# A change to a kernel

A Trainium2 kernel in raw Bass for eight cores. Each change is traced through the code before it is run; then its result is given, and at the end why.

## The inputs

From the reference program:

~~~python
kernel_name = 'mk_decoder_preln_d1_seqx_r4_e43b97'
~~~

The reference program's inputs, by name, type and shape, before any split over the cores:

~~~text
x: float32 [16, 112, 512]
ctx_2048: float32 [16, 375, 512]
mask_BxS2_ik0: int32 [16, 375]
L0_attn_Wq: float32 [512, 512]
L0_attn_Wk: float32 [512, 512]
L0_attn_Wv: float32 [512, 512]
L0_attn_Wo: float32 [512, 512]
L0_attn_Wdown: float32 [32, 32]
L0_attn_Wup: float32 [32, 32]
L0_xattn_Wq: float32 [512, 512]
L0_xattn_bq: float32 [512]
L0_xattn_Wk: float32 [512, 512]
L0_xattn_bk: float32 [512]
L0_xattn_Wv: float32 [512, 512]
L0_xattn_bv: float32 [512]
L0_xattn_Wo: float32 [512, 512]
L0_xattn_bo: float32 [512]
L0_xattn_ln_gamma: float32 [512]
L0_xattn_ln_beta: float32 [512]
L0_xattn_residual_scale: float32 []
L0_ffn_W1: float32 [2048, 512]
L0_ffn_W2: float32 [512, 2048]
L0_ffn_W3: float32 [2048, 512]
~~~

## The kernel

This version passes the check below. Parts that the changes do not touch are left out, as marked.

~~~python
import math
from contextlib import ExitStack
import concourse.bass as bass
from concourse import mybir
F32 = mybir.dt.float32
F32R = mybir.dt.float32r
I32 = mybir.dt.int32
ALU = mybir.AluOpType
ACT = mybir.ActivationFunctionType
AX_X = mybir.AxisListType.X
CORES = 8
B, T, D = 16, 112, 512
NB = B // CORES
S = 375
H, DH = 16, 32
F = 2048
P = 128
KC = D // P
HQ = P // DH
PT = NB * T
QT = HQ * T
KT = 3
KP = S // KT
SE = S + 1
EPS = 1e-5
SCALE = float(DH) ** -0.5
CLIP = 50.0
TOP, BOTTOM = math.exp(CLIP), math.exp(-CLIP)
HC = 256
CHUNKS = F // HC
FT = F // P
HSCALE = float(F) ** -0.5
W2T = 4
PIECES = FT // W2T
UNITS = NB * KC
TS = 4
HSLOTS = 6
GROUP = FT // 2
FFN_STEPS = [("rows", 0), ("rows", 1), ("turn", 0), ("rows", 2), ("turn", 1), ("had", 0), ("had", 1), ("rows", 3), ("turn", 2),
# ... lines 40 to 42 left out
HIDDEN_ORDER = [f for step, n in FFN_STEPS for f in ((2 * n, 2 * n + 1) if step == "turn" else (n,) if step == "up" else ())]
FFN_SPLITS = {("had", 1): "g0", ("had", 3): "g1", ("had", 7): "f6", ("had", 8): "f7", ("had", 12): "g2", ("had", 14): "g3"}
FFN_SPLITS_LO = {("had", 1): "g0", ("up", 8): "g1", ("up", 10): "f6", ("up", 11): "f7", ("up", 14): "g2", ("down", 0): "g3"}
FLY_AFTER = {("up", 9): (3, 4), ("up", 11): (7, 4), ("up", 12): (7, 8), ("up", 15): (11, 4)}
GROUP_AFTER = {("up", 13): 0}
CROSS_SPLITS = {0: ("f1", (0,)), 1: ("f1", (1,)), 2: ("f2", (0,)), 4: ("f2", (1,))}
SLOT = {"wk": 0, "wq": 1, "wv": 2, "ctx0": 0, "xk": 4, "ctx1": 1, "xv": 5, "wo": 3, "xq": 4, "xo": 0,
        "f0": 3, "f1": 1, "f2": 5, "f3": 4, "f4": 2, "f5": 0, "g0": 3, "g1": 1, "f6": 5, "f7": 4, "g2": 2, "g3": 0}
SPLITS = list(SLOT)
STAGED = [n for n in SPLITS if n not in ("wv", "ctx0")]
def on_pool(name, half):
    return name[0] in "fg" and half == 1
def hi_count(name, half):
    return 2 * SPLITS.index(name) + half + 1
def lo_count(name, half):
    done = [(n, h) for n in SPLITS for h in range(2) if on_pool(n, h) == on_pool(name, half)]
    return done.index((name, half)) + 1
def f32(ap):
    return ap.bitcast(F32)
def three_pass(pe, out, w, m, start, stop):
    pe.matmul(out, w[0], m[0], start=start, stop=False)
    pe.matmul(out, w[0], m[1], start=False, stop=False)
    return pe.matmul(out, w[1], m[0], start=False, stop=stop)
def both(pair, *index):
    return [part[index] for part in pair]
SEMS = ("zeroed kbd_zeroed consts_done w2_step rows_ready rsilu_done rhf_done turned ident_in diag_in had_in small_in wide_in bo_in "
        "stats_done aggr_done veps_done rstd_done xn_done xt_ready xt_hi_done xt_lo_done "
        "folds_ready folds_done had_done split_hi split_lo pool_lo "
        "k_ready kbd_hi_done kbd_lo_done q_ready qraw_done qf_ready q_hi_done q_lo_done v_ready v_done "
        "ck_ready ck_done cv_ready cv_done "
        "sc_ready mx_done bias_done exp_done rtotal_done norm_done pt_ready pt_done av_ready oraw_done "
        "of_ready ot_hi_done ot_lo_done y1_ready x1_done "
# ... lines 75 to 78 left out
def build(nc, dram):
    with ExitStack() as scope:
        home = {}
        cursor = [nc.sbuf_base]
        def sb(name, shape, dt=F32):
            home[name] = -(-cursor[0] // 32) * 32
            cursor[0] = home[name] + 4 * math.prod(shape[1:])
            return nc.alloc_sbuf_tensor_at(name, shape, dt, offset=home[name])
        def over(name, first, shape, dt=F32):
            return nc.alloc_sbuf_tensor_at(name, shape, dt, offset=home[first])
        def sem(name):
            return scope.enter_context(nc.semaphore(name))
        s = {n: sem(n) for n in SEMS}
        x_in = [sem(f"x_in_{j}") for j in range(NB)]
        arrived = {(n, h): sem(f"in_{n}_{h}") for n in SPLITS for h in range(2)}
        slots = [[sb(f"slot{n}_{part}", [P, KC * D], F32R) for part in ("hi", "lo")] for n in range(6)]
        raw = [sb(f"raw{n}", [P, KC * D]) for n in range(2)]
        x = sb("x", [T, NB, D])
        xn_rows = sb("xn", [P, NB * D])
        xn = xn_rows[0:T, :].rearrange("t (j d) -> t j d", j=NB)
        xt = [sb(f"xt_{part}", [P, KC, PT], F32R) for part in ("hi", "lo")]
        bd = [sb(f"bd_{part}", [P, KC, NB, HQ, T], F32R) for part in ("hi", "lo")]
        hs = [sb(f"hs_{part}", [P, KC * SE], F32R) for part in ("hi", "lo")]
        keys = over("keys", "hs_hi", [P, NB * KC * SE])
        cross = over("cross", "bd_hi", [P, KC * PT + 2 * NB * QT])
        k2 = keys[:].rearrange("p (j c s) -> p j c s", j=NB, c=KC)
        q2 = cross[:, 0:KC * PT].rearrange("p (c n) -> p c n", c=KC)
        work = sb("work", [P, 7680])
        ident = sb("ident", [P, P])
        had = sb("had", [P, P], F32R)
# ... lines 109 to 121 left out
        mx, bias = sb("mx", [T, KC, HQ]), sb("bias", [T, KC, HQ])
        total, rtotal = sb("total", [T, 2, HQ]), sb("rtotal", [T, 2, HQ])
        fence = sb("fence", [1, 1])
        bank = [scope.enter_context(nc.psum_tensor(f"bank{n}", [P, 512], F32)) for n in range(8)]
        down_bd, up_bd, had_raw = work[:, 0:P], work[:, P:2 * P], work[:, 2 * P:3 * P]
# ... lines 127 to 130 left out
        pt = work[0:T, 1920:1920 + 2 * QT].rearrange("t (b n) -> t b n", b=2)
# ... lines 132 to 139 left out
        at = FT * PT - NB * TS * HC
        rows_h = work[0:T, at:at + NB * TS * HC].rearrange("t (i n) -> t i n", n=HC)
        hsplit = [part[:, 0:HSLOTS * PT].rearrange("p (b t) -> p b t", b=HSLOTS) for part in hs]
        hid = [part[:].rearrange("p c j h t -> p (c j h t)").rearrange("p (f t) -> p f t", f=FT) for part in bd]
        def weight(name):
            return [part[:].rearrange("p (c d) -> p c d", c=KC) for part in slots[SLOT[name]]]
        def context(n):
            return [part[:, 0:KC * SE].rearrange("p (c s) -> p c s", c=KC) for part in slots[SLOT[f"ctx{n}"]]]
        QUERY_BANK = (4, 5, 6, 7)
        def out_bank(j, pair):
            return bank[4 + 2 * j + pair]
        GATE_BANK, UP_BANK = (2, 3), (0, 1)
# ... lines 152 to 154 left out
        def source(name):
            return {"wv": wv_raw, "ctx0": ctx0_raw}.get(name) if name in ("wv", "ctx0") else raw[STAGED.index(name) % 2][:]
# ... lines 157 to 163 left out
            return [src] + [part[:, r] for part in slots[SLOT[name]]]
        def slot_free(eng, name):
            for sem_name, value in {
                    "ctx0": (("k_ready", 2),), "ctx1": (("q_ready", 2),), "xq": (("ck_ready", 8),), "xo": (("cv_ready", 3),),
                    "f0": (("y1_ready", 2),), "f1": (("cv_ready", 6),), "f2": (("cv_ready", 6),), "f3": (("cq_ready", KC),),
                    "f4": (("x1_done", 1),), "f5": (("y2_ready", 2),), "g0": (("rows_ready", TS + 1),), "g1": (("rows_ready", TS + 2),),
                    "f6": (("rows_ready", TS + 3),), "f7": (("rows_ready", TS + 4),), "g2": (("up_ready", 2),), "g3": (("up_ready", 4),),
            }.get(name, ()):
                eng.wait_ge(s[sem_name], value)
        GROUP_STEPS = 2 * (2 * 2 + 1)
# ... lines 174 to 177 left out
        def _(sp):
            def load(name):
                before = STAGED[STAGED.index(name) - 2] if name in STAGED[2:] else None
                for half in range(2):
                    if before and before[0] == "g" and half == 1:
                        sp.wait_ge(s["w2_step"], 2 * int(before[1]) + 2)
                    elif before:
                        for h in range(2) if before[:3] == "ctx" or name[:3] == "ctx" else (half,):
                            sp.wait_ge(s["pool_lo" if on_pool(before, h) else "split_lo"], lo_count(before, h))
                    if name[:3] == "ctx":
                        n = KC * S // 2
                        dst = source(name)[:, half * n:(half + 1) * n]
                    elif name == "xo":
                        src = dram[name].rearrange("(h r) (m n) -> r h m n", h=HQ, m=KC)
                        dst = source(name).rearrange("p (h n) -> p h n", h=HQ)
                        hs_ = slice(2 * half, 2 * half + 2)
                        for mt in range(KC):
                            sp.dma_start(dst[DH * mt:DH * (mt + 1), hs_], src[:, hs_, mt]).then_inc(arrived[name, half], 16)
                        continue
                    else:
                        n = KC * D // 2
                        dst = source(name)[:, half * n:(half + 1) * n]
                    sp.dma_start(dst, dram[name][:, half * n:(half + 1) * n]).then_inc(arrived[name, half], 16)
            for j in range(NB):
                sp.dma_start(x[:, j], dram["x"][:, j]).then_inc(x_in[j], 16)
            sp.dma_start(ident[:], dram["ident"]).then_inc(s["ident_in"], 16)
            load("wk")
            load("wq")
            sp.wait_ge(s["zeroed"], 2)
            for g in range(HQ):
                r = slice(DH * g, DH * g + DH)
                sp.dma_start(down_bd[r, r], dram["wdown_t"]).then_inc(s["diag_in"], 16)
                sp.dma_start(up_bd[r, r], dram["wup"]).then_inc(s["diag_in"], 16)
            load("wv")
            load("ctx0")
            for dst, name in ((bq[:], "bq"), (bk[:], "bk"), (mask[:], "mask")):
                sp.dma_start(dst, dram[name]).then_inc(s["small_in"], 16)
            sp.dma_start(rs[:], dram["rs"].to_broadcast([P, 1])).then_inc(s["small_in"], 16)
            load("xk")
            sp.dma_start(had_raw, dram["had"]).then_inc(s["had_in"], 16)
            sp.dma_start(gamma, dram["gamma"].to_broadcast([T, D])).then_inc(s["wide_in"], 16)
            sp.dma_start(beta, dram["beta"].to_broadcast([T, D])).then_inc(s["wide_in"], 16)
            sp.dma_start(bv[:], dram["bv"].to_broadcast([KP, D])).then_inc(s["wide_in"], 16)
            for name in STAGED[3:]:
                load(name)
                if name == "xo":
                    sp.wait_ge(s["split_lo"], lo_count("ctx0", 1))
                    sp.dma_start(bo_row, dram["bo"]).then_inc(s["bo_in"], 16)
            for j in range(NB):
                sp.wait_ge(s["out_ready"], j + 1)
                sp.dma_start(dram["out"][j], x[:, j]).then_inc(s["out_done"], 16)
            sp.wait_ge(s["out_done"], 16 * NB)
        @block.gpsimd
        def _(pool):
            inverted = [0]
            def inverse_deviation(r, rows_):
                c = slice(rows_[0], rows_[-1] + 1)
                inverted[0] += 1
                pool.wait_ge(s["aggr_done"], NB * r + rows_[-1] + 1)
                pool.tensor_tensor(veps[:, c], mv[:, c, 1], eps[0:T, c], ALU.add).then_inc(s["veps_done"], 1)
                pool.wait_ge(s["veps_done"], inverted[0])
                pool.tensor_tensor(rstd[:, c], veps[:, c], minus_half[0:T, c], ALU.pow).then_inc(s["rstd_done"], 1)
            def normalise(u):
                pool.wait_ge(s["rtotal_done"], u + 1)
                pool.tensor_tensor(e[:, u % 2], e[:, u % 2], rtotal[:, u % 2].unsqueeze(2).to_broadcast([T, HQ, T]),
                                   ALU.mult).then_inc(s["norm_done"], 1)
# ... lines 244 to 252 left out
            def split_lo(name, parts=(0, 1)):
                pool.wait_ge(s["split_hi"], hi_count(name, 1))
                n = KC * D // 4
                r = slice(parts[0] * n, (parts[-1] + 1) * n)
                src, hi, lo = (a[:, r] for a in halves(name, 1))
                last = pool.tensor_tensor(lo, src, f32(hi), ALU.subtract)
                if parts[-1]:
                    last.then_inc(s["pool_lo"], 1)
# ... lines 261 to 269 left out
                pool.tensor_tensor(w2_diff[p % 2], a, b, ALU.subtract).then_inc(s["w2_step"], 1)
                pool.wait_ge(s["w2_step"], 2 * p + 1)
                pool.tensor_tensor(a, a, b, ALU.add).then_inc(s["w2_step"], 1)
            pool.memset(down_bd, 0.0).then_inc(s["zeroed"], 1)
            pool.memset(up_bd, 0.0).then_inc(s["zeroed"], 1)
            pool.memset(eps[:], EPS).then_inc(s["consts_done"], 1)
            pool.memset(minus_half[:], -0.5).then_inc(s["consts_done"], 1)
            pool.memset(ones[:], 1.0).then_inc(s["consts_done"], 1)
            pool.wait_ge(s["consts_done"], 3)
            for j in range(NB):
                inverse_deviation(0, (j,))
            for part in bd:
                pool.memset(f32(part[:]), 0.0).then_inc(s["kbd_zeroed"], 1)
            for u in range(UNITS):
                normalise(u)
            inverse_deviation(1, range(NB))
            pool.wait_ge(s["wide_in"], 48)
            pool.wait_ge(s["xn_done"], 4)
            for j in range(NB):
# ... lines 289 to 311 left out
        def _(pe):
            def split_ready(name, half=None):
                for h in range(2) if half is None else (half,):
                    pe.wait_ge(s["pool_lo" if on_pool(name, h) else "split_lo"], lo_count(name, h))
            def transpose_x(r, j, out):
                pe.wait_ge(s["xn_done"], NB * r + j + 1)
                for c in range(KC):
                    last = pe.transpose(out[:, c * T:(c + 1) * T], xn[:, j, c * P:(c + 1) * P], ident[0:T, 0:T])
                last.then_inc(s["xt_ready"], 1)
            def project(name, mts, out, ready, staged=False):
                w = weight(name)
                for o, mt in enumerate(mts):
                    for c in range(KC):
                        if staged and o == 0 and c % 2 == 0:
                            split_ready(name, c // 2)
                        last = three_pass(pe, out[:, o * PT:(o + 1) * PT], both(w, slice(None), c, slice(mt * P, (mt + 1) * P)),
                                          both(xt, slice(None), c), c == 0, c == KC - 1)
                last.then_inc(s[ready], 1)
            def rows(name, j, tokens, out, first=True):
                w = weight(name)
                for c in range(KC):
                    last = three_pass(pe, out, both(tokens, slice(None), c, slice(j * T, (j + 1) * T)), both(w, slice(None), c),
                                      first and c == 0, c == KC - 1)
                return last
            def context_keys(n, mt):
                w, ctx, out = weight("xk"), context(n), bank[4 + mt % 2]
                for c in range(KC):
                    last = three_pass(pe, out[:, 0:SE], both(w, slice(None), c, slice(mt * P, (mt + 1) * P)),
                                      both(ctx, slice(None), c), c == 0, c == KC - 1)
                last.then_inc(s["ck_ready"], 1)
            def context_values(n, kt, out, parts=range(KC)):
                w, ctx = weight("xv"), context(n)
                for c in parts:
                    last = three_pass(pe, out[0:KP, :], both(ctx, slice(None), c, slice(kt * KP, (kt + 1) * KP)),
                                      both(w, slice(None), c), c == 0, c == KC - 1)
                if KC - 1 in parts:
                    last.then_inc(s["cv_ready"], 1)
            def scores(u):
                j, mt = u // KC, u % KC
                if u >= 4:
                    pe.wait_ge(s["pt_done"], u - 3)
                three_pass(pe, bank[u % 4][0:T, 0:QT], both(xt, slice(None), mt, slice(j * T, (j + 1) * T)),
                           [part[:, mt, j].rearrange("p h t -> p (h t)") for part in bd], True, True).then_inc(s["sc_ready"], 1)
            def transpose_p(u):
                pe.wait_ge(s["norm_done"], u + 1)
                for h in range(HQ):
                    last = pe.transpose(bank[u % 4][0:T, h * T:(h + 1) * T], e[:, u % 2, h], ident[0:T, 0:T])
                last.then_inc(s["pt_ready"], 1)
            def attend(u):
                j, mt = u // KC, u % KC
                pe.wait_ge(s["pt_done"], u + 1)
                for h in range(HQ):
                    head = mt * HQ + h
                    last = pe.matmul(bank[6 + j][DH * h:DH * (h + 1), mt * T:(mt + 1) * T], v[:, j, head * DH:(head + 1) * DH],
                                     pt[:, u % 2, h * T:(h + 1) * T], start=True, stop=True)
                last.then_inc(s["av_ready"], 1)
            def fold_outputs(j):
                pe.wait_ge(s["oraw_done"], j + 1)
                pe.matmul(bank[6 + j][:, 0:QT], fold_v[:], oraw[:, j], start=True, stop=True).then_inc(s["of_ready"], 1)
            def self_output(j, out):
                pe.wait_ge(s["ot_lo_done"], j + 1)
                rows("wo", j, xt, out[0:T, :]).then_inc(s["y1_ready"], 1)
# ... lines 374 to 450 left out
            def down(f):
# ... lines 452 to 456 left out
                for j in range(NB):
                    last = three_pass(pe, bank[6 + j][0:T, :], both(hid, slice(None), f, slice(j * T, (j + 1) * T)),
                                      [part[:, at:at + D] for part in slots[SLOT[name]]], f == 0, f == FT - 1)
                    if f == FT - 1:
                        last.then_inc(s["y3_ready"], 1)
            pe.wait_ge(s["ident_in"], 16)
            for j in range(NB):
                transpose_x(0, j, bank[6 + j])
            pe.wait_ge(s["xt_lo_done"], 2)
            project("wk", (0, 1), bank[0], "k_ready", staged=True)
            project("wk", (2, 3), bank[1], "k_ready")
            pe.wait_ge(s["diag_in"], 16 * 2 * HQ)
            pe.matmul(bank[5][:, 0:P], down_bd, down_bd, start=True, stop=True)
            pe.matmul(bank[5][:, P:2 * P], down_bd, up_bd, start=True, stop=True).then_inc(s["folds_ready"], 1)
            project("wq", (0, 1), bank[2], "q_ready", staged=True)
            project("wq", (2, 3), bank[3], "q_ready")
            split_ready("wv")
            pe.wait_ge(s["folds_done"], 2)
            for j in range(NB):
                rows("wv", j, xt, bank[4 + j][0:T, :]).then_inc(s["v_ready"], 1)
            for half in range(2):
                pe.wait_ge(s["qraw_done"], half + 1)
                pe.matmul(bank[6 + half][:, 0:2 * PT], fold_q[:], qraw[:, 2 * half:2 * half + 2].rearrange("p c n -> p (c n)"),
                          start=True, stop=True).then_inc(s["qf_ready"], 1)
            split_ready("ctx0")
            split_ready("xk")
            pe.wait_ge(s["v_done"], 1)
            context_keys(0, 0)
            pe.wait_ge(s["kbd_lo_done"], KC)
            pe.wait_ge(s["qraw_done"], 2)
            for u in range(4):
                if u % 2 == 0:
                    pe.wait_ge(s["q_lo_done"], u // 2 + 1)
                scores(u)
            pe.wait_ge(s["v_done"], 2)
            context_keys(0, 1)
            pe.wait_ge(s["ck_done"], 1)
            context_keys(0, 2)
            for u in range(UNITS):
# ... lines 496 to 511 left out
                    pe.wait_ge(s["cv_done"], 1)
                    self_output(0, bank[4])
                attend(u)
                if u + 4 < UNITS:
                    scores(u + 4)
            pe.wait_ge(s["cv_done"], 2)
            context_values(0, 2, bank[5], (0,))
            fold_outputs(1)
# ... lines 520 to 570 left out
        def _(act):
            def split_hi(name, which=(0, 1)):
                for half in which:
                    if half == 0:
                        slot_free(act, name)
                    src, hi, _ = halves(name, half)
                    if name[0] == "g":
                        act.wait_ge(s["w2_step"], 2 * int(name[1]) + 2)
                    else:
                        act.wait_ge(arrived[name, half], 16 * KC if name == "xo" else 16)
                    act.activation(hi, src, ACT.Copy).then_inc(s["split_hi"], 1)
            def x_hi(r, j, src):
                act.wait_ge(s["xt_ready"], NB * r + j + 1)
                act.activation(xt[0][:, :, j * T:(j + 1) * T], src[:, 0:QT].rearrange("p (c t) -> p c t", c=KC),
                               ACT.Copy).then_inc(s["xt_hi_done"], 1)
            def diagonal_hi(mts, src, done):
                for o, mt in enumerate(mts):
                    for g in range(HQ):
                        r = slice(DH * g, DH * (g + 1))
                        dst, part = bd[0][r, mt, :, g], src[r, o * PT:(o + 1) * PT].rearrange("p (j t) -> p j t", j=NB)
                        last = act.activation(dst, part, ACT.Copy)
                    last.then_inc(s[done], 1)
            def context_keys(i):
                n, mt = i // KC, i % KC
                act.wait_ge(s["ck_ready"], i + 1)
                act.activation(k2[:, n, mt], bank[4 + mt % 2][:, 0:SE], ACT.Identity, bias=bk[:, mt:mt + 1]).then_inc(s["ck_done"], 1)
            def cross_query(mt):
                act.wait_ge(s["cq_ready"], mt + 1)
                act.activation(q2[:, mt], bank[QUERY_BANK[mt]][:, 0:PT], ACT.Identity, bias=bq[:, mt:mt + 1]).then_inc(s["q2_done"], 1)
            def exp(u):
                mt = u % KC
                act.wait_ge(s["bias_done"], u + 1)
                if u >= 2:
                    act.wait_ge(s["pt_ready"], u - 1)
                    act.wait_ge(s["rtotal_done"], u - 1)
                for h in range(HQ):
                    last = act.activation(e[:, u % 2, h], bank[u % 4][0:T, h * T:(h + 1) * T], ACT.Exp, bias=bias[:, mt, h:h + 1],
                                          scale=SCALE, accum_out=total[:, u % 2, h:h + 1])
                last.then_inc(s["exp_done"], 1)
            def pt_copy(u):
                act.wait_ge(s["pt_ready"], u + 1)
                if u >= 2:
                    act.wait_ge(s["av_ready"], u - 1)
                act.activation(pt[:, u % 2], bank[u % 4][0:T, 0:QT], ACT.Copy).then_inc(s["pt_done"], 1)
# ... lines 615 to 649 left out
            def hidden_hi(group):
                act.wait_ge(s["fly_step"], GROUP_STEPS * (group + 1))
                for f in range(group * GROUP, (group + 1) * GROUP, 2):
                    act.activation(hid[0][:, f:f + 2], fly[1][:, f:f + 2], ACT.Copy).then_inc(s["hid_hi_done"], 1)
            split_hi("wk", (0,))
            for j in range(NB):
                x_hi(0, j, bank[6 + j])
            split_hi("wk", (1,))
            split_hi("wq")
            split_hi("wv")
            act.wait_ge(s["kbd_zeroed"], 2)
            for half in range(2):
                act.wait_ge(s["k_ready"], half + 1)
                diagonal_hi((2 * half, 2 * half + 1), bank[half], "kbd_hi_done")
            for half in range(2):
                act.wait_ge(s["q_ready"], half + 1)
                act.activation(qraw[:, 2 * half:2 * half + 2].rearrange("p c n -> p (c n)"), bank[2 + half][:, 0:2 * PT],
                               ACT.Copy).then_inc(s["qraw_done"], 1)
            split_hi("ctx0")
            split_hi("xk")
            act.wait_ge(s["folds_done"], 2)
            act.wait_ge(s["had_done"], 1)
            for j in range(NB):
                act.wait_ge(s["v_ready"], j + 1)
                act.activation(v[:, j], bank[4 + j][0:T, :], ACT.Copy).then_inc(s["v_done"], 1)
            for half in range(2):
                act.wait_ge(s["qf_ready"], half + 1)
                act.activation(xt[0][:, 2 * half:2 * half + 2].rearrange("p c n -> p (c n)"), bank[6 + half][:, 0:2 * PT],
                               ACT.Copy).then_inc(s["q_hi_done"], 1)
            act.wait_ge(s["small_in"], 64)
            context_keys(0)
            exp(0)
# ... lines 682 to 740 left out
        def _(dve):
            def split_lo(name, which=(0, 1)):
                for half in which:
                    if not on_pool(name, half):
                        src, hi, lo = halves(name, half)
                        dve.wait_ge(s["split_hi"], hi_count(name, half))
                        dve.tensor_tensor(lo, src, f32(hi), ALU.subtract).then_inc(s["split_lo"], 1)
            def statistics(r, rows_):
                for j in rows_:
                    n = NB * r + j
                    dve.bn_stats(st[:, j], x[:, j]).then_inc(s["stats_done"], 1)
                dve.wait_ge(s["stats_done"], n + 1)
                dve.memset(fence[:], 0.0)
                for j in rows_:
                    dve.bn_aggr(mv[:, j], st[:, j]).then_inc(s["aggr_done"], 1)
            def apply(r, rows_, ready):
                dve.wait_ge(s["rstd_done"], ready)
                for j in rows_:
                    dve.tensor_scalar(xn[:, j], x[:, j], mv[:, j, 0:1], rstd[:, j:j + 1], ALU.subtract, ALU.mult).then_inc(s["xn_done"], 1)
            def x_lo(r, j, src):
                dve.wait_ge(s["xt_hi_done"], NB * r + j + 1)
                dve.tensor_tensor(xt[1][:, :, j * T:(j + 1) * T], src[:, 0:QT].rearrange("p (c t) -> p c t", c=KC),
                                  f32(xt[0][:, :, j * T:(j + 1) * T]), ALU.subtract).then_inc(s["xt_lo_done"], 1)
            def diagonal_lo(mts, src, hi_done, done):
                dve.wait_ge(s[hi_done], mts[-1] + 1)
                for o, mt in enumerate(mts):
                    for g in range(HQ):
                        r = slice(DH * g, DH * (g + 1))
                        hi, lo = bd[0][r, mt, :, g], bd[1][r, mt, :, g]
                        part = src[r, o * PT:(o + 1) * PT].rearrange("p (j t) -> p j t", j=NB)
                        last = dve.tensor_tensor(lo, part, f32(hi), ALU.subtract)
                    last.then_inc(s[done], 1)
            def context_values(i, src):
                dve.wait_ge(s["cv_ready"], i + 1)
                dve.tensor_tensor(v2[:, i // KT, i % KT], src[0:KP, :], bv[:], ALU.add).then_inc(s["cv_done"], 1)
            def maximum(u):
                mt = u % KC
                dve.wait_ge(s["sc_ready"], u + 1)
                if u >= 4:
                    dve.wait_ge(s["exp_done"], u - 3)
                dve.reduce_max(mx[:, mt], bank[u % 4][0:T, 0:QT].rearrange("t (h k) -> t h k", h=HQ), AX_X).then_inc(s["mx_done"], 1)
                dve.wait_ge(s["mx_done"], u + 1)
                dve.tensor_scalar(bias[:, mt], mx[:, mt], -SCALE, None, ALU.mult).then_inc(s["bias_done"], 1)
            def invert_total(u):
                dve.wait_ge(s["exp_done"], u + 1)
                if u >= 2:
                    dve.wait_ge(s["norm_done"], u - 1)
                dve.reciprocal(rtotal[:, u % 2], total[:, u % 2]).then_inc(s["rtotal_done"], 1)
# ... lines 789 to 833 left out
            def rows_hidden(i):
                dve.wait_ge(s["rsilu_done"], i + 1)
                dve.tensor_tensor(rows_h[:, i], gs[0:T, i % 2], bank[i % 4][0:T, HC:2 * HC], ALU.mult).then_inc(s["rhf_done"], 1)
# ... lines 837 to 867 left out
                statistics(0, (j,))
            for j in range(NB):
                apply(0, (j,), j + 1)
            split_lo("wk", (0,))
            for j in range(NB):
                x_lo(0, j, bank[6 + j])
            split_lo("wk", (1,))
            split_lo("wq")
            split_lo("wv")
            dve.wait_ge(s["folds_ready"], 1)
            dve.tensor_copy(fold_q[:], bank[5][:, 0:P]).then_inc(s["folds_done"], 1)
            dve.tensor_copy(fold_v[:], bank[5][:, P:2 * P]).then_inc(s["folds_done"], 1)
            for half in range(2):
                diagonal_lo((2 * half, 2 * half + 1), bank[half], "kbd_hi_done", "kbd_lo_done")
            split_lo("ctx0")
            split_lo("xk")
            dve.wait_ge(s["had_in"], 16)
            dve.tensor_copy(had[:], had_raw).then_inc(s["had_done"], 1)
            for half in range(2):
                dve.wait_ge(s["q_hi_done"], half + 1)
                dve.tensor_tensor(xt[1][:, 2 * half:2 * half + 2].rearrange("p c n -> p (c n)"), bank[6 + half][:, 0:2 * PT],
                                  f32(xt[0][:, 2 * half:2 * half + 2].rearrange("p c n -> p (c n)")), ALU.subtract).then_inc(s["q_lo_done"], 1)
            dve.wait_ge(s["small_in"], 64)
            maximum(0)
            maximum(1)
            split_lo("ctx1", (0,))
            invert_total(0)
            maximum(2)
            maximum(3)
# ... lines 897 to 991 left out
    def stationary(w):
        return w.T.reshape(KC, P, D).transpose(1, 0, 2).reshape(P, KC * D)
    def column(v):
        return v.reshape(KC, P).T
    def hidden(w):
        return w.T.reshape(KC, P, CHUNKS, HC).transpose(2, 1, 0, 3).reshape(CHUNKS, P, KC * HC)
# ... lines 998 to 1018 left out
        own = {"x": i["x"][r].transpose(1, 0, 2), "mask": i["mask_BxS2_ik0"][r].reshape(NB, KT, KP).transpose(2, 0, 1).reshape(KP, NB * KT)}
# ... lines 1020 to 1023 left out
def kernel(**inputs):
# ... lines 1025 to 1029 left out
    dram = {n[3:]: nc.dram_tensor(n, a.shape, mybir.dt.from_np(a.dtype), kind="ExternalInput").ap() for n, a in cores[0].items()}
    dram["out"] = nc.dram_tensor("out", (NB, T, D), F32, kind="ExternalOutput").ap()
# ... lines 1032 to 1035 left out
~~~

## The check

Each version is built for the chip and then run in the instruction-level simulator with its race detector on. The run must end, and the outputs must be finite and agree with the reference within bounds. A version can fail by a data race, a semaphore race, a deadlock, NaN or inf, wrong values, a read of memory that it has not written, or a refusal by the build. The simulator fills memory that was never written with NaN and refuses most reads of bytes that still belong to an earlier tile.

## Change 1, to the kernel above

~~~diff
--- before.py
+++ after.py
@@ -46,10 +46,11 @@
 FLY_AFTER = {("up", 9): (3, 4), ("up", 11): (7, 4), ("up", 12): (7, 8), ("up", 15): (11, 4)}
 GROUP_AFTER = {("up", 13): 0}
 CROSS_SPLITS = {0: ("f1", (0,)), 1: ("f1", (1,)), 2: ("f2", (0,)), 4: ("f2", (1,))}
-SLOT = {"wk": 0, "wq": 1, "wv": 2, "ctx0": 0, "xk": 4, "ctx1": 1, "xv": 5, "wo": 3, "xq": 4, "xo": 0,
+SLOT = {"wv": 2, "ctx0": 0, "xk": 4, "ctx1": 1, "xv": 5, "wo": 3, "xq": 4, "xo": 0,
         "f0": 3, "f1": 1, "f2": 5, "f3": 4, "f4": 2, "f5": 0, "g0": 3, "g1": 1, "f6": 5, "f7": 4, "g2": 2, "g3": 0}
+PLAIN = ["wq", "wk"]
 SPLITS = list(SLOT)
-STAGED = [n for n in SPLITS if n not in ("wv", "ctx0")]
+STAGED = PLAIN + [n for n in SPLITS if n not in ("wv", "ctx0")]
 def on_pool(name, half):
     return name[0] in "fg" and half == 1
 def hi_count(name, half):
@@ -65,10 +66,10 @@
     return pe.matmul(out, w[1], m[0], start=False, stop=stop)
 def both(pair, *index):
     return [part[index] for part in pair]
-SEMS = ("zeroed kbd_zeroed consts_done w2_step rows_ready rsilu_done rhf_done turned ident_in diag_in had_in small_in wide_in bo_in "
-        "stats_done aggr_done veps_done rstd_done xn_done xt_ready xt_hi_done xt_lo_done "
+SEMS = ("zeroed consts_done w2_step rows_ready rsilu_done rhf_done turned ident_in diag_in had_in small_in wide_in bo_in "
+        "stats_done aggr_done veps_done rstd_done xn_done xt_ready x32_done xt_hi_done xt_lo_done "
         "folds_ready folds_done had_done split_hi split_lo pool_lo "
-        "k_ready kbd_hi_done kbd_lo_done q_ready qraw_done qf_ready q_hi_done q_lo_done v_ready v_done "
+        "k_ready ks_done q_ready qraw_done qf_ready qs_done v_ready v_done "
         "ck_ready ck_done cv_ready cv_done "
         "sc_ready mx_done bias_done exp_done rtotal_done norm_done pt_ready pt_done av_ready oraw_done "
         "of_ready ot_hi_done ot_lo_done y1_ready x1_done "
@@ -90,18 +91,20 @@
             return scope.enter_context(nc.semaphore(name))
         s = {n: sem(n) for n in SEMS}
         x_in = [sem(f"x_in_{j}") for j in range(NB)]
-        arrived = {(n, h): sem(f"in_{n}_{h}") for n in SPLITS for h in range(2)}
+        arrived = {(n, h): sem(f"in_{n}_{h}") for n in PLAIN + SPLITS for h in range(2)}
         slots = [[sb(f"slot{n}_{part}", [P, KC * D], F32R) for part in ("hi", "lo")] for n in range(6)]
         raw = [sb(f"raw{n}", [P, KC * D]) for n in range(2)]
         x = sb("x", [T, NB, D])
         xn_rows = sb("xn", [P, NB * D])
         xn = xn_rows[0:T, :].rearrange("t (j d) -> t j d", j=NB)
         xt = [sb(f"xt_{part}", [P, KC, PT], F32R) for part in ("hi", "lo")]
-        bd = [sb(f"bd_{part}", [P, KC, NB, HQ, T], F32R) for part in ("hi", "lo")]
+        hid_rows = [sb(f"hid_{part}", [P, FT * PT], F32R) for part in ("hi", "lo")]
         hs = [sb(f"hs_{part}", [P, KC * SE], F32R) for part in ("hi", "lo")]
         keys = over("keys", "hs_hi", [P, NB * KC * SE])
-        cross = over("cross", "bd_hi", [P, KC * PT + 2 * NB * QT])
+        cross = over("cross", "hid_hi", [P, KC * PT + 2 * NB * QT])
         k2 = keys[:].rearrange("p (j c s) -> p j c s", j=NB, c=KC)
+        own = over("own", "hid_lo", [P, 3 * KC * PT])
+        x32, ks, qs = (own[:, n * KC * PT:(n + 1) * KC * PT].rearrange("p (c n) -> p c n", c=KC) for n in range(3))
         q2 = cross[:, 0:KC * PT].rearrange("p (c n) -> p c n", c=KC)
         work = sb("work", [P, 7680])
         ident = sb("ident", [P, P])
@@ -140,7 +143,7 @@
         at = FT * PT - NB * TS * HC
         rows_h = work[0:T, at:at + NB * TS * HC].rearrange("t (i n) -> t i n", n=HC)
         hsplit = [part[:, 0:HSLOTS * PT].rearrange("p (b t) -> p b t", b=HSLOTS) for part in hs]
-        hid = [part[:].rearrange("p c j h t -> p (c j h t)").rearrange("p (f t) -> p f t", f=FT) for part in bd]
+        hid = [part[:].rearrange("p (f t) -> p f t", f=FT) for part in hid_rows]
         def weight(name):
             return [part[:].rearrange("p (c d) -> p c d", c=KC) for part in slots[SLOT[name]]]
         def context(n):
@@ -164,7 +167,7 @@
             return [src] + [part[:, r] for part in slots[SLOT[name]]]
         def slot_free(eng, name):
             for sem_name, value in {
-                    "ctx0": (("k_ready", 2),), "ctx1": (("q_ready", 2),), "xq": (("ck_ready", 8),), "xo": (("cv_ready", 3),),
+                    "xq": (("ck_ready", 8),), "xo": (("cv_ready", 3),),
                     "f0": (("y1_ready", 2),), "f1": (("cv_ready", 6),), "f2": (("cv_ready", 6),), "f3": (("cq_ready", KC),),
                     "f4": (("x1_done", 1),), "f5": (("y2_ready", 2),), "g0": (("rows_ready", TS + 1),), "g1": (("rows_ready", TS + 2),),
                     "f6": (("rows_ready", TS + 3),), "f7": (("rows_ready", TS + 4),), "g2": (("up_ready", 2),), "g3": (("up_ready", 4),),
@@ -178,6 +181,9 @@
         def _(sp):
             def load(name):
                 before = STAGED[STAGED.index(name) - 2] if name in STAGED[2:] else None
+                if before in PLAIN:
+                    sp.wait_ge(s["q_ready" if before == "wq" else "k_ready"], 2)
+                    before = None
                 for half in range(2):
                     if before and before[0] == "g" and half == 1:
                         sp.wait_ge(s["w2_step"], 2 * int(before[1]) + 2)
@@ -187,7 +193,7 @@
                     if name[:3] == "ctx":
                         n = KC * S // 2
                         dst = source(name)[:, half * n:(half + 1) * n]
-                    elif name == "xo":
+                    elif name in ("wo", "xo"):
                         src = dram[name].rearrange("(h r) (m n) -> r h m n", h=HQ, m=KC)
                         dst = source(name).rearrange("p (h n) -> p h n", h=HQ)
                         hs_ = slice(2 * half, 2 * half + 2)
@@ -201,13 +207,8 @@
             for j in range(NB):
                 sp.dma_start(x[:, j], dram["x"][:, j]).then_inc(x_in[j], 16)
             sp.dma_start(ident[:], dram["ident"]).then_inc(s["ident_in"], 16)
+            load("wq")
             load("wk")
-            load("wq")
-            sp.wait_ge(s["zeroed"], 2)
-            for g in range(HQ):
-                r = slice(DH * g, DH * g + DH)
-                sp.dma_start(down_bd[r, r], dram["wdown_t"]).then_inc(s["diag_in"], 16)
-                sp.dma_start(up_bd[r, r], dram["wup"]).then_inc(s["diag_in"], 16)
             load("wv")
             load("ctx0")
             for dst, name in ((bq[:], "bq"), (bk[:], "bk"), (mask[:], "mask")):
@@ -218,7 +219,7 @@
             sp.dma_start(gamma, dram["gamma"].to_broadcast([T, D])).then_inc(s["wide_in"], 16)
             sp.dma_start(beta, dram["beta"].to_broadcast([T, D])).then_inc(s["wide_in"], 16)
             sp.dma_start(bv[:], dram["bv"].to_broadcast([KP, D])).then_inc(s["wide_in"], 16)
-            for name in STAGED[3:]:
+            for name in STAGED[STAGED.index("xk") + 1:]:
                 load(name)
                 if name == "xo":
                     sp.wait_ge(s["split_lo"], lo_count("ctx0", 1))
@@ -278,8 +279,6 @@
             pool.wait_ge(s["consts_done"], 3)
             for j in range(NB):
                 inverse_deviation(0, (j,))
-            for part in bd:
-                pool.memset(f32(part[:]), 0.0).then_inc(s["kbd_zeroed"], 1)
             for u in range(UNITS):
                 normalise(u)
             inverse_deviation(1, range(NB))
@@ -327,6 +326,14 @@
                         last = three_pass(pe, out[:, o * PT:(o + 1) * PT], both(w, slice(None), c, slice(mt * P, (mt + 1) * P)),
                                           both(xt, slice(None), c), c == 0, c == KC - 1)
                 last.then_inc(s[ready], 1)
+            def project_plain(name, mts, out, ready):
+                w = source(name).rearrange("p (c d) -> p c d", c=KC)
+                for o, mt in enumerate(mts):
+                    for c in range(KC):
+                        if mts[0] == 0 and o == 0 and c % 2 == 0:
+                            pe.wait_ge(arrived[name, c // 2], 16)
+                        last = pe.matmul(out[:, o * PT:(o + 1) * PT], w[:, c, mt * P:(mt + 1) * P], x32[:, c], start=c == 0, stop=c == KC - 1)
+                last.then_inc(s[ready], 1)
             def rows(name, j, tokens, out, first=True):
                 w = weight(name)
                 for c in range(KC):
@@ -346,24 +353,29 @@
                                       both(w, slice(None), c), c == 0, c == KC - 1)
                 if KC - 1 in parts:
                     last.then_inc(s["cv_ready"], 1)
-            def scores(u):
-                j, mt = u // KC, u % KC
-                if u >= 4:
-                    pe.wait_ge(s["pt_done"], u - 3)
-                three_pass(pe, bank[u % 4][0:T, 0:QT], both(xt, slice(None), mt, slice(j * T, (j + 1) * T)),
-                           [part[:, mt, j].rearrange("p h t -> p (h t)") for part in bd], True, True).then_inc(s["sc_ready"], 1)
+            def scores(us):
+                for u in us:
+                    if u >= 4:
+                        pe.wait_ge(s["pt_done"], u - 3)
+                for mt in range(KC):
+                    for u in us:
+                        j, h = u // HQ, u % HQ
+                        r, tokens = slice(DH * h, DH * (h + 1)), slice(j * T, (j + 1) * T)
+                        last = pe.matmul(bank[h][0:T, mt * T:(mt + 1) * T], qs[r, mt, tokens], ks[r, mt, tokens], start=True, stop=True)
+                        if mt == KC - 1:
+                            last.then_inc(s["sc_ready"], 1)
             def transpose_p(u):
                 pe.wait_ge(s["norm_done"], u + 1)
                 for h in range(HQ):
                     last = pe.transpose(bank[u % 4][0:T, h * T:(h + 1) * T], e[:, u % 2, h], ident[0:T, 0:T])
                 last.then_inc(s["pt_ready"], 1)
             def attend(u):
-                j, mt = u // KC, u % KC
+                j, h = u // HQ, u % HQ
                 pe.wait_ge(s["pt_done"], u + 1)
-                for h in range(HQ):
+                for mt in range(KC):
                     head = mt * HQ + h
-                    last = pe.matmul(bank[6 + j][DH * h:DH * (h + 1), mt * T:(mt + 1) * T], v[:, j, head * DH:(head + 1) * DH],
-                                     pt[:, u % 2, h * T:(h + 1) * T], start=True, stop=True)
+                    last = pe.matmul(bank[6 + j][DH * mt:DH * (mt + 1), h * T:(h + 1) * T], v[:, j, head * DH:(head + 1) * DH],
+                                     pt[:, u % 2, mt * T:(mt + 1) * T], start=True, stop=True)
                 last.then_inc(s["av_ready"], 1)
             def fold_outputs(j):
                 pe.wait_ge(s["oraw_done"], j + 1)
@@ -462,32 +474,30 @@
             pe.wait_ge(s["ident_in"], 16)
             for j in range(NB):
                 transpose_x(0, j, bank[6 + j])
-            pe.wait_ge(s["xt_lo_done"], 2)
-            project("wk", (0, 1), bank[0], "k_ready", staged=True)
-            project("wk", (2, 3), bank[1], "k_ready")
+            pe.wait_ge(s["x32_done"], 2)
+            project_plain("wq", (0, 1), bank[2], "q_ready")
+            project_plain("wq", (2, 3), bank[3], "q_ready")
             pe.wait_ge(s["diag_in"], 16 * 2 * HQ)
             pe.matmul(bank[5][:, 0:P], down_bd, down_bd, start=True, stop=True)
             pe.matmul(bank[5][:, P:2 * P], down_bd, up_bd, start=True, stop=True).then_inc(s["folds_ready"], 1)
-            project("wq", (0, 1), bank[2], "q_ready", staged=True)
-            project("wq", (2, 3), bank[3], "q_ready")
-            split_ready("wv")
+            project_plain("wk", (0, 1), bank[0], "k_ready")
+            project_plain("wk", (2, 3), bank[1], "k_ready")
             pe.wait_ge(s["folds_done"], 2)
-            for j in range(NB):
-                rows("wv", j, xt, bank[4 + j][0:T, :]).then_inc(s["v_ready"], 1)
             for half in range(2):
                 pe.wait_ge(s["qraw_done"], half + 1)
                 pe.matmul(bank[6 + half][:, 0:2 * PT], fold_q[:], qraw[:, 2 * half:2 * half + 2].rearrange("p c n -> p (c n)"),
                           start=True, stop=True).then_inc(s["qf_ready"], 1)
+            split_ready("wv")
+            pe.wait_ge(s["xt_lo_done"], 2)
+            rows("wv", 0, xt, bank[4][0:T, :]).then_inc(s["v_ready"], 1)
+            pe.wait_ge(s["ks_done"], 2)
+            pe.wait_ge(s["qs_done"], 2)
+            scores(range(HQ))
+            rows("wv", 1, xt, bank[5][0:T, :]).then_inc(s["v_ready"], 1)
             split_ready("ctx0")
             split_ready("xk")
             pe.wait_ge(s["v_done"], 1)
             context_keys(0, 0)
-            pe.wait_ge(s["kbd_lo_done"], KC)
-            pe.wait_ge(s["qraw_done"], 2)
-            for u in range(4):
-                if u % 2 == 0:
-                    pe.wait_ge(s["q_lo_done"], u // 2 + 1)
-                scores(u)
             pe.wait_ge(s["v_done"], 2)
             context_keys(0, 1)
             pe.wait_ge(s["ck_done"], 1)
@@ -512,8 +522,8 @@
                     pe.wait_ge(s["cv_done"], 1)
                     self_output(0, bank[4])
                 attend(u)
-                if u + 4 < UNITS:
-                    scores(u + 4)
+                if u in (1, 3):
+                    scores((u + 3, u + 4))
             pe.wait_ge(s["cv_done"], 2)
             context_values(0, 2, bank[5], (0,))
             fold_outputs(1)
@@ -577,19 +587,12 @@
                     if name[0] == "g":
                         act.wait_ge(s["w2_step"], 2 * int(name[1]) + 2)
                     else:
-                        act.wait_ge(arrived[name, half], 16 * KC if name == "xo" else 16)
+                        act.wait_ge(arrived[name, half], 16 * KC if name in ("wo", "xo") else 16)
                     act.activation(hi, src, ACT.Copy).then_inc(s["split_hi"], 1)
             def x_hi(r, j, src):
                 act.wait_ge(s["xt_ready"], NB * r + j + 1)
                 act.activation(xt[0][:, :, j * T:(j + 1) * T], src[:, 0:QT].rearrange("p (c t) -> p c t", c=KC),
                                ACT.Copy).then_inc(s["xt_hi_done"], 1)
-            def diagonal_hi(mts, src, done):
-                for o, mt in enumerate(mts):
-                    for g in range(HQ):
-                        r = slice(DH * g, DH * (g + 1))
-                        dst, part = bd[0][r, mt, :, g], src[r, o * PT:(o + 1) * PT].rearrange("p (j t) -> p j t", j=NB)
-                        last = act.activation(dst, part, ACT.Copy)
-                    last.then_inc(s[done], 1)
             def context_keys(i):
                 n, mt = i // KC, i % KC
                 act.wait_ge(s["ck_ready"], i + 1)
@@ -598,14 +601,14 @@
                 act.wait_ge(s["cq_ready"], mt + 1)
                 act.activation(q2[:, mt], bank[QUERY_BANK[mt]][:, 0:PT], ACT.Identity, bias=bq[:, mt:mt + 1]).then_inc(s["q2_done"], 1)
             def exp(u):
-                mt = u % KC
+                h = u % HQ
                 act.wait_ge(s["bias_done"], u + 1)
                 if u >= 2:
                     act.wait_ge(s["pt_ready"], u - 1)
                     act.wait_ge(s["rtotal_done"], u - 1)
-                for h in range(HQ):
-                    last = act.activation(e[:, u % 2, h], bank[u % 4][0:T, h * T:(h + 1) * T], ACT.Exp, bias=bias[:, mt, h:h + 1],
-                                          scale=SCALE, accum_out=total[:, u % 2, h:h + 1])
+                for mt in range(KC):
+                    last = act.activation(e[:, u % 2, mt], bank[h][0:T, mt * T:(mt + 1) * T], ACT.Exp, bias=bias[:, h, mt:mt + 1],
+                                          scale=SCALE, accum_out=total[:, u % 2, mt:mt + 1])
                 last.then_inc(s["exp_done"], 1)
             def pt_copy(u):
                 act.wait_ge(s["pt_ready"], u + 1)
@@ -651,31 +654,35 @@
                 act.wait_ge(s["fly_step"], GROUP_STEPS * (group + 1))
                 for f in range(group * GROUP, (group + 1) * GROUP, 2):
                     act.activation(hid[0][:, f:f + 2], fly[1][:, f:f + 2], ACT.Copy).then_inc(s["hid_hi_done"], 1)
-            split_hi("wk", (0,))
-            for j in range(NB):
-                x_hi(0, j, bank[6 + j])
-            split_hi("wk", (1,))
-            split_hi("wq")
-            split_hi("wv")
-            act.wait_ge(s["kbd_zeroed"], 2)
-            for half in range(2):
-                act.wait_ge(s["k_ready"], half + 1)
-                diagonal_hi((2 * half, 2 * half + 1), bank[half], "kbd_hi_done")
-            for half in range(2):
+            act.wait_ge(s["zeroed"], 2)
+            for g in range(HQ):
+                r = slice(DH * g, DH * g + DH)
+                act.dma_start(down_bd[r, r], dram["wdown_t"]).then_inc(s["diag_in"], 16)
+                act.dma_start(up_bd[r, r], dram["wup"]).then_inc(s["diag_in"], 16)
+            for j in range(NB):
+                act.wait_ge(s["x32_done"], j + 1)
+                act.activation(xt[0][:, :, j * T:(j + 1) * T], x32[:, :, j * T:(j + 1) * T], ACT.Copy).then_inc(s["xt_hi_done"], 1)
+            def raw_queries(half):
                 act.wait_ge(s["q_ready"], half + 1)
                 act.activation(qraw[:, 2 * half:2 * half + 2].rearrange("p c n -> p (c n)"), bank[2 + half][:, 0:2 * PT],
                                ACT.Copy).then_inc(s["qraw_done"], 1)
+            def own_keys(half):
+                act.wait_ge(s["k_ready"], half + 1)
+                act.activation(ks[:, 2 * half:2 * half + 2].rearrange("p c n -> p (c n)"), bank[half][:, 0:2 * PT],
+                               ACT.Copy).then_inc(s["ks_done"], 1)
+            raw_queries(0)
+            raw_queries(1)
+            split_hi("wv", (0,))
+            own_keys(0)
+            split_hi("wv", (1,))
+            own_keys(1)
             split_hi("ctx0")
-            split_hi("xk")
             act.wait_ge(s["folds_done"], 2)
             act.wait_ge(s["had_done"], 1)
             for j in range(NB):
                 act.wait_ge(s["v_ready"], j + 1)
                 act.activation(v[:, j], bank[4 + j][0:T, :], ACT.Copy).then_inc(s["v_done"], 1)
-            for half in range(2):
-                act.wait_ge(s["qf_ready"], half + 1)
-                act.activation(xt[0][:, 2 * half:2 * half + 2].rearrange("p c n -> p (c n)"), bank[6 + half][:, 0:2 * PT],
-                               ACT.Copy).then_inc(s["q_hi_done"], 1)
+            split_hi("xk")
             act.wait_ge(s["small_in"], 64)
             context_keys(0)
             exp(0)
@@ -761,26 +768,24 @@
                 dve.wait_ge(s["xt_hi_done"], NB * r + j + 1)
                 dve.tensor_tensor(xt[1][:, :, j * T:(j + 1) * T], src[:, 0:QT].rearrange("p (c t) -> p c t", c=KC),
                                   f32(xt[0][:, :, j * T:(j + 1) * T]), ALU.subtract).then_inc(s["xt_lo_done"], 1)
-            def diagonal_lo(mts, src, hi_done, done):
-                dve.wait_ge(s[hi_done], mts[-1] + 1)
-                for o, mt in enumerate(mts):
-                    for g in range(HQ):
-                        r = slice(DH * g, DH * (g + 1))
-                        hi, lo = bd[0][r, mt, :, g], bd[1][r, mt, :, g]
-                        part = src[r, o * PT:(o + 1) * PT].rearrange("p (j t) -> p j t", j=NB)
-                        last = dve.tensor_tensor(lo, part, f32(hi), ALU.subtract)
-                    last.then_inc(s[done], 1)
+            def own_x(j):
+                dve.wait_ge(s["xt_ready"], j + 1)
+                dve.tensor_copy(x32[:, :, j * T:(j + 1) * T], bank[6 + j][:, 0:QT].rearrange("p (c t) -> p c t", c=KC)).then_inc(s["x32_done"], 1)
+            def own_x_lo(j):
+                dve.wait_ge(s["xt_hi_done"], j + 1)
+                dve.tensor_tensor(xt[1][:, :, j * T:(j + 1) * T], x32[:, :, j * T:(j + 1) * T], f32(xt[0][:, :, j * T:(j + 1) * T]),
+                                  ALU.subtract).then_inc(s["xt_lo_done"], 1)
             def context_values(i, src):
                 dve.wait_ge(s["cv_ready"], i + 1)
                 dve.tensor_tensor(v2[:, i // KT, i % KT], src[0:KP, :], bv[:], ALU.add).then_inc(s["cv_done"], 1)
             def maximum(u):
-                mt = u % KC
+                h = u % HQ
                 dve.wait_ge(s["sc_ready"], u + 1)
                 if u >= 4:
                     dve.wait_ge(s["exp_done"], u - 3)
-                dve.reduce_max(mx[:, mt], bank[u % 4][0:T, 0:QT].rearrange("t (h k) -> t h k", h=HQ), AX_X).then_inc(s["mx_done"], 1)
+                dve.reduce_max(mx[:, h], bank[h][0:T, 0:QT].rearrange("t (c k) -> t c k", c=KC), AX_X).then_inc(s["mx_done"], 1)
                 dve.wait_ge(s["mx_done"], u + 1)
-                dve.tensor_scalar(bias[:, mt], mx[:, mt], -SCALE, None, ALU.mult).then_inc(s["bias_done"], 1)
+                dve.tensor_scalar(bias[:, h], mx[:, h], -SCALE, None, ALU.mult).then_inc(s["bias_done"], 1)
             def invert_total(u):
                 dve.wait_ge(s["exp_done"], u + 1)
                 if u >= 2:
@@ -868,28 +873,24 @@
                 statistics(0, (j,))
             for j in range(NB):
                 apply(0, (j,), j + 1)
-            split_lo("wk", (0,))
-            for j in range(NB):
-                x_lo(0, j, bank[6 + j])
-            split_lo("wk", (1,))
-            split_lo("wq")
-            split_lo("wv")
+            for j in range(NB):
+                own_x(j)
+            for j in range(NB):
+                own_x_lo(j)
             dve.wait_ge(s["folds_ready"], 1)
             dve.tensor_copy(fold_q[:], bank[5][:, 0:P]).then_inc(s["folds_done"], 1)
             dve.tensor_copy(fold_v[:], bank[5][:, P:2 * P]).then_inc(s["folds_done"], 1)
+            split_lo("wv")
             for half in range(2):
-                diagonal_lo((2 * half, 2 * half + 1), bank[half], "kbd_hi_done", "kbd_lo_done")
+                dve.wait_ge(s["qf_ready"], half + 1)
+                dve.tensor_copy(qs[:, 2 * half:2 * half + 2].rearrange("p c n -> p (c n)"), bank[6 + half][:, 0:2 * PT]).then_inc(s["qs_done"], 1)
             split_lo("ctx0")
-            split_lo("xk")
             dve.wait_ge(s["had_in"], 16)
             dve.tensor_copy(had[:], had_raw).then_inc(s["had_done"], 1)
-            for half in range(2):
-                dve.wait_ge(s["q_hi_done"], half + 1)
-                dve.tensor_tensor(xt[1][:, 2 * half:2 * half + 2].rearrange("p c n -> p (c n)"), bank[6 + half][:, 0:2 * PT],
-                                  f32(xt[0][:, 2 * half:2 * half + 2].rearrange("p c n -> p (c n)")), ALU.subtract).then_inc(s["q_lo_done"], 1)
             dve.wait_ge(s["small_in"], 64)
             maximum(0)
             maximum(1)
+            split_lo("xk")
             split_lo("ctx1", (0,))
             invert_total(0)
             maximum(2)
~~~

### Trace

1. The hunks in order.
 - Constants: `wk` and `wq` leave `SLOT`/`SPLITS`. `PLAIN` is added, and `STAGED` begins wq, wk.
 - `SEMS`: the kbd, q_hi and q_lo names go; `x32_done`, `ks_done`, `qs_done` come.
 - Buffers: `bd` becomes `hid_rows`, and `own` (x32, ks, qs) lies over `hid_lo`.
 - `slot_free` loses ctx0 and ctx1.
 - SP: waits for the plain names, a permuted `wo`, and the diagonal DMAs moved to ACT.
 - Pool: the bd memsets go.
 - PE: `project_plain`, row-tiled `scores`, `attend` by h, and a new prologue order.
 - ACT: x32 split, `raw_queries`, `own_keys`, `exp` by h.
 - DVE: `own_x`, `own_x_lo`, the qs copy, `maximum` by h, and xk's split after `maximum(1)`.

2. Space and aliasing. The old `bd` part held 4·2·4·112 = 3584 words, and the new `FT * PT` = 16·224 = 3584. `own` takes 3·4·224 = 2688 and `cross` 896+1792 = 2688, so both fit. No SBUF growth.

3. Staging. wq uses raw0 and wk raw1; xk returns to raw0 and ctx1 to raw1, as before. Is raw0 overwritten while PE still reads it? `sp.wait_ge(s["q_ready" if before == "wq" else "k_ready"], 2)` follows the last projection matmul, and `before = None` skips the split waits. Chunks 0 and 1 lie in half 0 (1024 words), chunks 2 and 3 in half 1, matching `arrived[name, c // 2]`.

4. Counts. `hi_count("wv",0)` is 1, ctx0 gives 3 and 4, xk 5 and 6; ACT issues wv0, wv1, ctx0, xk in that order. On DVE the order is wv, ctx0, xk, ctx1. `lo_count` drops four and so do the increments.

5. Same-engine x32 read. `own_x_lo(j)` reads what DVE wrote, but it waits on `xt_hi_done` j+1, which ACT raises only after `x32_done` j+1. The order is transitive. Both SBUF inputs start at partition 0.

6. PSUM in the prologue. Banks 6 and 7 hold the transposes; PE waits `x32_done` 2 before anything later writes them. Banks 2 and 3 are freed by `qraw_done`, banks 0 and 1 by `ks_done` 2. `scores(range(HQ))` then takes banks 0 to 3. Bank 5 is freed by `folds_done` 2 before V row 1. Banks 6 and 7 are read into qs before `qs_done` 2, which PE passes before any `attend`.

7. Row tiles. Head h uses partitions 32h to 32h+31 of both operands and writes only `bank[h]`. The Trainium skill's TensorE page requires 32-aligned starts, and its PSUM page forbids different row tiles in one bank at once; one bank per row tile meets both. Each score matmul is its own group, so a start that clears bits loses no partial sum.

8. Head order. `attend` puts head mt·4+h at partitions 32mt, columns h·T. The `wo` load places source partition 32h+r, chunk m at partition 32m+r, chunk h, so contraction rows match. Four DMAs per half give 64, and ACT waits `16 * KC` = 64.

9. Deadlock question. `scores((4, 5))` after `attend(1)` waits `pt_done` 1 and 2; `attend(1)` already waited 2. `scores((6, 7))` after `attend(3)` needs 3 and 4, and `attend(3)` waited 4. Whether DVE calls `maximum(6)` before `invert_total(3)` is in the left-out lines, so that stays undecided. In the prologue, ACT waits `had_done`; DVE reaches it after qf and ctx0, and SP sends `had` after xk, which needs only `q_ready` 2. DVE's `split_lo("xk")` needs ACT's xk split, which follows two V copies; PE issues both V rows before `split_ready("xk")`. No cycle in the printed part.

10. The diagonal DMAs. ACT waits `zeroed` 2, issues eight, and `diag_in` reaches 128 = 16·2·4, PE's value.

11. Removed first writers of slots 0 and 1. Before, wk filled all 2048 columns of slot 0, hi and lo, and wq those of slot 1, before ctx0 and ctx1 replaced part. Now ctx0 and ctx1 are the first users. Do they fill all that is read? The context view is `part[:, 0:KC * SE]` with SE = 376, so chunk c covers columns 376c to 376c+375. The load brings `n = KC * S // 2` = 750 words per half, two chunks of 375, 1500 in all, against 1504 in the view. The source holds nothing for column 375 of each chunk.

12. Does PE read that column? `three_pass(pe, out[:, 0:SE], ..., both(ctx, slice(None), c, ...` has the moving operand `both(ctx, slice(None), c)`, all 376 columns. Yes: the pad of hi and lo is read in `context_keys(0, 0)`, and ACT then copies `bank[4 + mt % 2][:, 0:SE]` into k2. `context_values` stops at 3·125 = 375 and is not concerned.

13. Who else might write the pad? `halves` is partly left out, so its exact context view is unseen; the 1500 loaded words cannot supply four more. In the printed ACT prologue, `split_hi("ctx0")` only copies a source to hi. The printed Pool prologue sets only down_bd, up_bd, eps, minus_half and ones. DVE lines before `statistics` are left out. In the old order a pad set there would have been overwritten by wk, so nothing needed it: the old pad was finite because the weights had been there. The diff adds no memset.

14. Consequence: columns 375, 751, 1127 and 1503 of slot 0, hi and lo, are unwritten at PE's first context-key matmul. The NaN stays in output column 375 and in k2's pad; finite outputs might survive, but the read itself is of bytes never written.

15. Weighing: orders, banks, counts and the head permutation hold. The pad column that lost its accidental first writer is met on every schedule, unless the unseen part of `halves` fills it. Forecast: the run stops on a read of unwritten memory in `context_keys(0, 0)`, and NaN on the way is the near alternative name for it.

Verdict before the run: it reads memory that it has not written, or goes out of bounds (chance of passing: 24 in 100).

### Result

The version read memory that it had not written, or went out of bounds.

~~~text
RuntimeError: Attempt to read data for sbuf tensor slot0_hi_49 (id: 6) accessed memory that's partially uninitialized
~~~

## Trying a fix

Steps 11 to 14 found it: `slot0_hi` in the message is the context tile whose pad column 375 of each chunk lost its first writer `wk`. `slot0_lo` and both parts of slot 1, formerly filled by `wq`, share the slip. A repair can write all four pads before PE reads.

~~~diff
--- before.py
+++ after.py
@@ -67,5 +67,5 @@
 def both(pair, *index):
     return [part[index] for part in pair]
-SEMS = ("zeroed consts_done w2_step rows_ready rsilu_done rhf_done turned ident_in diag_in had_in small_in wide_in bo_in "
+SEMS = ("zeroed pads_zeroed consts_done w2_step rows_ready rsilu_done rhf_done turned ident_in diag_in had_in small_in wide_in bo_in "
         "stats_done aggr_done veps_done rstd_done xn_done xt_ready x32_done xt_hi_done xt_lo_done "
         "folds_ready folds_done had_done split_hi split_lo pool_lo "
@@ -277,4 +277,7 @@
             pool.memset(minus_half[:], -0.5).then_inc(s["consts_done"], 1)
             pool.memset(ones[:], 1.0).then_inc(s["consts_done"], 1)
+            for n in range(2):
+                for part in context(n):
+                    pool.memset(f32(part[:, :, S:SE]), 0.0).then_inc(s["pads_zeroed"], 1)
             pool.wait_ge(s["consts_done"], 3)
             for j in range(NB):
@@ -495,4 +498,5 @@
             scores(range(HQ))
             rows("wv", 1, xt, bank[5][0:T, :]).then_inc(s["v_ready"], 1)
+            pe.wait_ge(s["pads_zeroed"], 4)
             split_ready("ctx0")
             split_ready("xk")
@@ -677,4 +681,5 @@
             split_hi("wv", (1,))
             own_keys(1)
+            act.wait_ge(s["pads_zeroed"], 4)
             split_hi("ctx0")
             act.wait_ge(s["folds_done"], 2)
~~~

Four memsets cover columns 375, 751, 1127 and 1503 in hi and lo of slots 0 and 1, and the count of 4 is reached without any wait on Pool. ACT and PE both wait for it before touching a context, so later slot writers are ordered too. No buffer grows. What remains open is the left-out attention loop under paired scores, and reads that the removed `bd` memsets may have covered. Chance of passing: 80 in 100.

The patched version passed the check.

The run confirms that writing the pads of slots 0 and 1 removes the fault, though the patched version was not run on a chip. It ends without deadlock, so the paired scores the forecast left open pass too. The patch cures the fault. Its ACT wait is more order than needed, since PE waits itself and ACT's context words exclude the pad; no run tested either wait alone. Loading padded contexts is another place to mend.

## Why change 1 failed

The check's rule decides the case: the simulator refuses a plain matmul's read of bytes never written, even when their values may not matter. Before the change the weight splits of all 2048 columns left finite words in the pad.

Each pad column feeds only output column 375, since a matmul column depends on its own moving column. Whether that column of `k2` is used later stands in left-out lines, so harm is unclear.

The trace in hindsight. The forecast was right; steps 11 to 13 decided it. The result settles step 13's doubt about the unseen part of `halves`: it does not fill the pad. The reads of the lo pad and of slot 1's pad come later in PE's order and were not reached in the failing version, though the repair covers them. Step 9's later-unit ordering rested on left-out lines; the patched version ends without deadlock in the simulator.

To carry over. When a change moves a tensor out of a shared slot, compare the words the next user loads with the words its readers' views cover, because the departed tensor may have been the only writer of the padding.
